# Causal masking for the row maximum of the last query tile moved from the tensor engine to a fused vector-engine instruction

A Trainium2 kernel in raw Bass, reviewed for correctness before it was run.

## The reference

~~~python
import numpy as np
import jax
import jax.numpy as jnp
def _softmax(x, axis=-1):
    return jax.nn.softmax(x, axis=axis)
def _gelu(x):
    return jax.nn.gelu(x, approximate=True)
def _silu(x):
    return jax.nn.silu(x)
def _sigmoid(x):
    return jax.nn.sigmoid(x)
def _layernorm(x, axis=-1, eps=1e-05):
    m = jnp.mean(x, axis=axis, keepdims=True)
    v = jnp.var(x, axis=axis, keepdims=True)
    return (x - m) / jnp.sqrt(v + eps)
def _scatter_add(tgt, idx, src, axis=0):
    return tgt.at[idx].add(src)
def _segment_sum(src, seg, n):
    return jax.ops.segment_sum(src, seg, n)
kernel_name = 'mk_seq_postln_d1_jaxref_r8_f984d6'
def setup_inputs(seed: int=0):
    np.random.seed(seed)
    _w = jnp.asarray
    def _L0_attn_setup():
        import jax, jax.numpy as jnp
        import numpy as np
        B, T, C = (2, 256, 128)
        NH = 16
        HD = C // NH
        def build_alibi_bias(n_head, max_len):
            slopes = jnp.arange(1, n_head + 1, dtype=jnp.float32) / n_head
            ar = jnp.arange(max_len, dtype=jnp.float32)
            return slopes[:, None, None] * (ar[None, None, :] - ar[None, :, None])
        key = jax.random.key(seed)
        ks = jax.random.split(key, 7)
        s = 0.02
        return {'x': jax.random.normal(ks[0], (B, T, C), dtype=jnp.float32), 'q_w': jax.random.normal(ks[1], (C, C), dtype=jnp.float32) * s, 'q_b': jnp.zeros((C,), dtype=jnp.float32), 'kv_w': jax.random.normal(ks[2], (C, 2 * C), dtype=jnp.float32) * s, 'kv_b': jnp.zeros((2 * C,), dtype=jnp.float32), 'o_w': jax.random.normal(ks[3], (C, C), dtype=jnp.float32) * s, 'o_b': jnp.zeros((C,), dtype=jnp.float32)}
    _L0_attn_in = _L0_attn_setup()
    def _L0_ffn_setup():
        import jax, jax.numpy as jnp
        import numpy as np
        TOP_K = 2
        def _ffn(x, gw, uw, dw):
            return jax.nn.silu(x @ gw.T) * (x @ uw.T) @ dw.T
        key = jax.random.key(seed)
        ks = jax.random.split(key, 8)
        w = lambda k, shape: jax.random.normal(k, shape, jnp.float32) * 0.02
        return dict(x=jax.random.normal(ks[0], (4, 256, 128), jnp.float32), gate_w=w(ks[1], (8, 128)), expert_gate=w(ks[2], (8, 352, 128)), expert_up=w(ks[3], (8, 352, 128)), expert_down=w(ks[4], (8, 128, 352)), shared_gate=w(ks[5], (352, 128)), shared_up=w(ks[6], (352, 128)), shared_down=w(ks[7], (128, 352)))
    _L0_ffn_in = _L0_ffn_setup()
    _d = {'L0_attn_x': _L0_attn_in['x'], 'L0_attn_q_w': _L0_attn_in['q_w'], 'L0_attn_q_b': _L0_attn_in['q_b'], 'L0_attn_kv_w': _L0_attn_in['kv_w'], 'L0_attn_kv_b': _L0_attn_in['kv_b'], 'L0_attn_o_w': _L0_attn_in['o_w'], 'L0_attn_o_b': _L0_attn_in['o_b'], 'L0_ffn_gate_w': _L0_ffn_in['gate_w'], 'L0_ffn_expert_gate': _L0_ffn_in['expert_gate'], 'L0_ffn_expert_up': _L0_ffn_in['expert_up'], 'L0_ffn_expert_down': _L0_ffn_in['expert_down'], 'L0_ffn_shared_gate': _L0_ffn_in['shared_gate'], 'L0_ffn_shared_up': _L0_ffn_in['shared_up'], 'L0_ffn_shared_down': _L0_ffn_in['shared_down']}
    _x0 = _d['L0_attn_x']
    _d['L0_attn_x'] = jax.random.normal(jax.random.fold_in(jax.random.key(seed), 1), (16, 512, 128), dtype=_x0.dtype)
    del _x0
    return _d
def reference(L0_attn_x, L0_attn_q_w, L0_attn_q_b, L0_attn_kv_w, L0_attn_kv_b, L0_attn_o_w, L0_attn_o_b, L0_ffn_gate_w, L0_ffn_expert_gate, L0_ffn_expert_up, L0_ffn_expert_down, L0_ffn_shared_gate, L0_ffn_shared_up, L0_ffn_shared_down):
    def _L0_attn_ref(x, q_w, q_b, kv_w, kv_b, o_w, o_b):
        import jax, jax.numpy as jnp
        import numpy as np
        B, T, C = (2, 256, 128)
        NH = 16
        HD = C // NH
        def build_alibi_bias(n_head, max_len):
            slopes = jnp.arange(1, n_head + 1, dtype=jnp.float32) / n_head
            ar = jnp.arange(max_len, dtype=jnp.float32)
            return slopes[:, None, None] * (ar[None, None, :] - ar[None, :, None])
        Bx, Tx, Cx = x.shape
        q = (x @ q_w + q_b).reshape(Bx, Tx, NH, HD).transpose(0, 2, 1, 3)
        kv = (x @ kv_w + kv_b).reshape(Bx, Tx, 2, NH, HD).transpose(2, 0, 3, 1, 4)
        k, v = (kv[0], kv[1])
        att = jnp.einsum('bhqd,bhkd->bhqk', q, k) * (1.0 / np.sqrt(HD))
        att = att + build_alibi_bias(NH, Tx)[None]
        causal = jnp.tril(jnp.ones((Tx, Tx), dtype=bool))
        att = jnp.where(causal[None, None], att, -jnp.inf)
        att = jax.nn.softmax(att, axis=-1)
        y = jnp.einsum('bhqk,bhkd->bhqd', att, v)
        y = y.transpose(0, 2, 1, 3).reshape(Bx, Tx, Cx)
        return y @ o_w + o_b
    def _L0_ffn_ref(x, gate_w, expert_gate, expert_up, expert_down, shared_gate, shared_up, shared_down):
        import jax, jax.numpy as jnp
        import numpy as np
        TOP_K = 2
        def _ffn(x, gw, uw, dw):
            return jax.nn.silu(x @ gw.T) * (x @ uw.T) @ dw.T
        B, S, H = x.shape
        xf = x.reshape(-1, H)
        T = xf.shape[0]
        E = expert_gate.shape[0]
        shared = _ffn(xf, shared_gate, shared_up, shared_down)
        logits = xf @ gate_w.T
        probs = jax.nn.softmax(logits, axis=-1)
        topw, topi = jax.lax.top_k(probs, TOP_K)
        topw = topw / (topw.sum(-1, keepdims=True) + 1e-20)
        comb = jnp.zeros((T, E), xf.dtype).at[jnp.arange(T)[:, None], topi].add(topw)
        def body(acc, ws):
            gw, uw, dw, wcol = ws
            return (acc + _ffn(xf, gw, uw, dw) * wcol[:, None], None)
        routed, _ = jax.lax.scan(body, jnp.zeros_like(xf), (expert_gate, expert_up, expert_down, comb.T))
        return (shared + routed).reshape(B, S, H)
    x = L0_attn_x
    x = _layernorm(x + _L0_attn_ref(x, L0_attn_q_w, L0_attn_q_b, L0_attn_kv_w, L0_attn_kv_b, L0_attn_o_w, L0_attn_o_b), axis=-1)
    x = _layernorm(x + _L0_ffn_ref(x, L0_ffn_gate_w, L0_ffn_expert_gate, L0_ffn_expert_up, L0_ffn_expert_down, L0_ffn_shared_gate, L0_ffn_shared_up, L0_ffn_shared_down), axis=-1)
    return x
_drawn_inputs = setup_inputs
def setup_inputs(seed=0):
    import zlib
    import numpy as np
    out = dict(_drawn_inputs(seed))
    spreads = {'L0_attn_q_b': (0.0, 0.8), 'L0_attn_kv_b': (0.0, 0.351), 'L0_attn_o_b': (0.0, 0.1)}
    factors = {'L0_attn_q_w': 8.0,
     'L0_ffn_gate_w': 8.0,
     'L0_ffn_expert_gate': 8.0,
     'L0_ffn_expert_up': 8.0,
     'L0_ffn_expert_down': 8.0,
     'L0_ffn_shared_gate': 5.908,
     'L0_ffn_shared_up': 5.853,
     'L0_ffn_shared_down': 5.877}
    for name, (base, spread) in spreads.items():
        noise = np.random.default_rng([zlib.crc32(name.encode()), seed]).standard_normal(out[name].shape)
        drawn = base * np.exp(spread * noise) if base else spread * noise
        out[name] = jnp.asarray(drawn.astype(out[name].dtype))
    for name, factor in factors.items():
        out[name] = (out[name] * factor).astype(out[name].dtype)
    return out
~~~

## The kernel before

This version passed the check below.

Parts that the change does not touch are left out, as marked.

~~~python
from contextlib import ExitStack
import concourse.bass as bass
import numpy as np
from concourse import mybir
F32 = mybir.dt.float32
BF16 = mybir.dt.bfloat16
F32R = mybir.dt.float32r
I32 = mybir.dt.int32
U16 = mybir.dt.uint16
ALU = mybir.AluOpType
ACT = mybir.ActivationFunctionType
AX = mybir.AxisListType
P = 128
B, T, C = 16, 512, 128
NH, HD = 16, 8
QT = T // P
NTILE = B * QT
QUAD = 4
NQUAD = NH // QUAD
UNITS = 10
SB, MB = 3, 3
SEQ_UNITS = NQUAD * UNITS
MAXB = 40
PARTS = 3
ROW_TILES, ROWS, SLOTS = 2, 64, 8
Q_PARTS = (0, 1, 2, 0, 1, 0)
K_PARTS = (0, 0, 0, 1, 1, 2)
ORDERS = ROWS // HD
LOADS = 2 * len(Q_PARTS) + 1
PROD = len(Q_PARTS)
EXTRA = (ORDERS - PROD) * HD
BIAS_ROWS = 4
MAX_AT_ROW = 0
BIAS_ROW = PARTS
CUT_ROW = BIAS_ROW + BIAS_ROWS
CUT = 64
STACKS = 3
STACK_ROWS_IN = 16 * (2 * (ORDERS - PROD) - 1)
VW = 32
SCALE = 1.0 / float(np.sqrt(HD))
NEG = -1.0e38
EPS = 1e-5
def bf16_bits(a):
    return (np.ascontiguousarray(a, np.float32).view(np.uint32) >> np.uint32(16)).astype(np.uint16)
def place_of(h):
    return h % ROW_TILES, h // ROW_TILES
def rows_of(h, count):
    tile, slot = place_of(h)
    return slice(ROWS * tile, ROWS * tile + count), slot
# ... lines 50 to 63 left out
    k[MAX_AT_ROW:MAX_AT_ROW + PARTS] = 1
    block = np.arange(T) // CUT
    for r in range(T // CUT - 1):
        q[CUT_ROW + r] = block == r
        k[CUT_ROW + r] = np.where(block > r, NEG, 0)
    assert CUT_ROW + T // CUT - 1 <= EXTRA
    return tuple(bf16_bits(a.reshape(ORDERS - PROD, HD, SLOTS, ROW_TILES, T).transpose(0, 3, 1, 2, 4)
                           .reshape(ORDERS - PROD, ROW_TILES * HD, SLOTS, T)) for a in (q, k))
def causal_constants():
    row, col = np.arange(P)[:, None] % ROWS, np.arange(P)[None, :]
    half = np.stack([col == row, col == row + ROWS], axis=1).astype(np.float32)
    later = np.where(col[:, 0:CUT] > row, NEG, 0).astype(np.float32)
    return bf16_bits(half), bf16_bits(np.stack([later, later], axis=1))
def max_stage(n):
    return 2 if n < 10 else 1
class Step:
    def __init__(self, number, parity, every):
        self.number, self.parity, self.every = number, parity, every
    def has(self, off):
        return self.every or 0 <= self.number + off < B
    def chained(self):
        return 0 <= self.number - 1 < B - 1
    def first(self, off):
        return not self.every and self.number + off == 0
    def at(self, off, per_seq, done):
# ... lines 89 to 91 left out
    def par(self, off):
        return (self.parity + off) % 2
    def stack(self, off):
        return (self.number + off) % STACKS
    def loaded(self, off):
# ... lines 97 to 102 left out
    return QUAD + hh, 0 if kt == 1 else 3 * P, T - kt * P
KEY_TILES = (0, 1, 3, 2)
NEEDS = (QUAD, 2 * QUAD, 2 * QUAD, UNITS)
def max_blocks(n):
    quad, m = divmod(n, 10)
    if m < QUAD:
        return [(quad * QUAD + (m ^ 1), 3, 0)]
    if m < 2 * QUAD:
        h = quad * QUAD + (m - QUAD ^ 1)
        return [(h, 0, 0), (h, 2, P)]
    h = quad * QUAD + (m + 1) % 2
    return [(h, 1, 0), (h + 2, 1, 2 * P)]
DIAGONAL = (slice(3, 4), slice(0, 4, 3), slice(1, 4, 2))
MAX_AT = (10, 20, 30, 0)
PLACES = {
    "PE": {0: "xt", 1: "pv0", 3: "q", 4: "pv1", 6: "pv2", 7: "k", 8: "pv3", 10: "y0", 12: "pv0 y1", 13: "pv1", 14: "pv2",
        16: "y2", 17: "pv3 y3", 19: "v", 20: "pv0 yn", 23: "o", 24: "pv1", 25: "pv2 rt", 26: "pv3", 30: "pv0", 32: "m",
        33: "pv1", 34: "pv2", 35: "x1t", 36: "pv3", 37: "lg"},
    "ACT": {0: "xt", 3: "q", 7: "k", 8: "keep", 13: "qr", 14: "kr", 16: "keep", 20: "yn", 25: "keep", 28: "ln0", 29: "ln1",
        30: "ln2", 31: "m", 33: "mr ln3", 35: "x1t", 37: "keep"},
    "POOL": {10: "res", 11: "qr", 15: "kr", 23: "rstd"},
    "DVE": {4: "qs", 8: "ks", 10: "y0", 12: "y1", 15: "y2", 16: "y3", 18: "v", 23: "o", 25: "rt", 31: "m", 33: "mr", 37: "lg"},
}
def plan(engine, g):
    in_order = []
# ... lines 128 to 131 left out
ROUTE_AT = 9
SCATTER_AT = (10, 13)
READERS = {
# ... lines 135 to 140 left out
STAGE = {"xt": 2, "q": 2, "k": 2, "qs": 2, "ks": 2, "qr": 2, "kr": 2, "v": 1, "m": 1, "mr": 1, "yn": -1, "o": -1, "ln0": -1, "ln1": -1, "ln2": -1, "ln3": -1, "x1t": -1, "lg": -1,
         "rt": 0, "y0": -1, "y1": -1, "y2": -1, "y3": -1}
BANK_ORDER = [j for g in range(NQUAD) for j in plan("PE", g) if j in READERS]
# ... lines 144 to 155 left out
NE = 8
F = 352
FCH = [(j, min(P, F - j)) for j in range(0, F, P)]
NCH = len(FCH)
TURN = 4
CHUNKS = 2
CT = NTILE // CHUNKS
GROUPS = CHUNKS * NE
CSLOT = 2 * CT + NE - 1
ZEROED = -(-CSLOT * CHUNKS // B) * B // CHUNKS
NSLOT = CHUNKS * CSLOT
RW = C + 1
def routing(dve, S, keep, c, prefix):
# ... lines 169 to 206 left out
    after()
    dve.tensor_tensor(chosen[:], one[0][:], one[1][:], ALU.add).then_inc(S["chosen"], 1)
    yield "chosen"
    dve.wait_ge(S["prefix_ps"], 2)
# ... lines 211 to 243 left out
    dve.tensor_tensor(place[:], prefix[:, 0:CT * NE].rearrange("p (t e) -> p t e", e=NE),
                      running[:].rearrange("p e t -> p t e"), ALU.add).then_inc(S["placed"], 1)
    yield
    dve.wait_ge(S["placed"], 1)
# ... lines 248 to 263 left out
                            in_=keep["x1"][:, c * CT + t, :], in_offset=None).then_inc(done, 16)
def attention(nc, io, dram, keep):
    with ExitStack() as ctx:
        def sb(name, shape, dt=F32):
            return ctx.enter_context(nc.sbuf_tensor(name, shape, dt))
        def ps(name, cols=T):
            return ctx.enter_context(nc.psum_tensor(name, [P, cols], F32))
        def sem(name):
            return ctx.enter_context(nc.semaphore(name))
        ident = keep["ident"]
        halves = sb("halves", [P, 2, P], BF16)
        causal = sb("causal", [P, 2, CUT], BF16)
        zeros = sb("zeros", [P, RW])
        wkv_in = sb("wkv_in", [P, 2 * C])
        wq = sb("wq", [P, C])
        wq_scaled = sb("wq_scaled", [P, C])
        wk = wkv_in[:, 0:C]
        wo, ob, gw = keep["wo"], keep["ob"], keep["gw"]
        qb = sb("qb", [P, 1])
        qb_scaled = sb("qb_scaled", [P, 1])
        kb = sb("kb", [P, 1])
        vb = sb("vb", [P, C])
        xin = [sb(f"xin{n}", [P, QT, C]) for n in range(2)]
        xT = [sb(f"xT{n}", [P, T]) for n in range(2)]
        qstack = [sb(f"qstack{n}", [P, SLOTS, T], BF16) for n in range(STACKS)]
# ... lines 289 to 320 left out
        S = {n: sem(n) for n in names}
        x_loaded = [S["x_loaded0"], S["x_loaded1"]]
        CONSTS, CONSTS_READY = 16 * 5, 7
# ... lines 324 to 332 left out
        with nc.Block() as block:
            @block.sync
            def _(sp):
# ... lines 336 to 355 left out
                def load_stack(st):
                    buffer, done = st.stack(2), stack_loaded[st.stack(2)]
                    if st.number + 2 >= STACKS:
                        sp.wait_ge(S["unit_ready"], st.at(2 - STACKS, SEQ_UNITS, SEQ_UNITS))
                    sp.dma_start(qstack[buffer][PROD:P:ORDERS, :, :].bitcast(U16), io["qstack_rows"][0]).then_inc(done, 16)
                    for w, part in ((0, 0), (1, 0), (0, 1), (0, 2), (1, 1), (1, 2)):
                        stack, order = ((qstack[buffer], Q_PARTS), (kstack[buffer], K_PARTS))[w]
                        sp.wait_ge(S[("qk_high", "qk_mid", "qk_low")[part]], st.at(2, 2, w + 1))
                        for n in range(len(order)):
                            if order[n] == part:
                                sp.dma_start(stack[n:P:ORDERS, :, :], parts[:, w, part, :]).then_inc(done, 16)
                def body(st):
                    if st.has(3):
# ... lines 369 to 379 left out
                    if st.has(0):
# ... lines 381 to 384 left out
                        sp.dma_start(dram["x_sorted"][chunk][turn // CHUNKS * rows:(turn // CHUNKS + 1) * rows, :]
                                     .rearrange("(n p) c -> p n c", p=P),
                                     zeros[:].unsqueeze(1).to_broadcast([P, rows // P, RW])).then_inc(S["rows_zeroed"], 16)
                    if st.first(2):
                        load_later()
# ... lines 390 to 409 left out
            def _(pe):
                pe.wait_ge(S["const_loaded"], CONSTS)
                def transposes(srcs, done):
                    for n, src in enumerate(srcs):
                        last = pe.transpose(misc[0:src.shape[1], n * P:(n + 1) * P], src, ident[:])
                    last.then_inc(S[done], 1)
                def job(st, name):
                    ready(pe, st, name)
# ... lines 418 to 420 left out
                    elif name in ("q", "k"):
# ... lines 422 to 424 left out
                        w = wq_scaled[:] if name == "q" else wk
                        pe.matmul(misc[:], w, xT[st.par(2)][:], start=True, stop=True).then_inc(S[name + "_ps"], 1)
                    elif name == "v":
                        for i in range(QT):
                            last = pe.matmul(misc[:, i * P:(i + 1) * P], xT[st.par(1)][:, i * P:(i + 1) * P],
                                             wkv_in[:, C:2 * C], start=True, stop=True)
                        last.then_inc(S["v_ps"], 1)
                    elif name == "m":
                        pe.wait_ge(S["rowmax_ready"], st.at(1, 1, 1))
# ... lines 434 to 443 left out
                    elif name == "o":
# ... lines 445 to 447 left out
                        for i in range(QT):
                            last = pe.matmul(misc[:, i * P:(i + 1) * P], ynT[:, i * P:(i + 1) * P], wo[:],
                                             start=True, stop=True)
                        last.then_inc(S["o_ps"], 1)
                    elif name == "rt":
                        pe.wait_ge(S["chosen"], 1)
# ... lines 454 to 456 left out
                        for n, ones in enumerate((keep["before"], keep["onesb"])):
                            pe.matmul(misc[:, n * CT * NE:(n + 1) * CT * NE], ones[:], tokens,
                                      start=True, stop=True).then_inc(S["prefix_ps"], 1)
                    elif name == "x1t":
                        pe.wait_ge(S["x1_done"], st.at(-1, QT, QT))
                        transposes([keep["x1"][:, (st.number - 1) * QT + i, 0:C] for i in range(QT)], "x1T_ps")
                    elif name == "lg":
                        pe.wait_ge(S["x1T_ready"], st.at(-1, 1, 1))
                        for i in range(QT):
                            last = pe.matmul(misc[:, i * 8:(i + 1) * 8], x1T[:, i * P:(i + 1) * P], gw[:],
                                             start=True, stop=True)
                        last.then_inc(S["lg_ps"], 1)
                def max_bank(st, n):
                    off = max_stage(n)
                    if n == 0:
                        if st.first(off):
                            pe.wait_ge(S["masks_loaded"], 48)
                        if st.number + off < STACKS:
                            pe.wait_ge(S[f"stack_rows_loaded{st.stack(off)}"], STACK_ROWS_IN)
                        pe.wait_ge(stack_loaded[st.stack(off)], st.loaded(off))
                    if n >= MB or not st.first(off):
                        pe.wait_ge(S["max_taken"], st.at(off, MAXB, n - MB + 1))
                    bank = maxed[st.at(off, MAXB, n) % MB]
                    q, ks = qstack[st.stack(off)], kstack[st.stack(off)]
                    blocks, kind = max_blocks(n), n % 10 // QUAD
                    first = True
                    for h, i, col in blocks:
                        rows, slot = rows_of(h, ROWS)
                        pe.matmul(bank[:, col:col + (i + 1) * P], q[rows, slot, i * P:(i + 1) * P],
                                  ks[rows, slot, 0:(i + 1) * P], start=first, stop=False, skip_group_check=True)
                        first = False
                    rows = rows_of(blocks[0][0], ROWS)[0]
                    diagonal = bank[:].rearrange("p (j c t) -> p j c t", c=P // CUT, t=CUT)[:, DIAGONAL[kind]]
                    for half in range(P // CUT):
                        done = pe.matmul(diagonal[:, :, half, :], halves[rows, half, :], causal[rows, 0:1 if kind == 0 else 2, :],
                                         start=False, stop=half == 1, skip_group_check=True)
                    done.then_inc(S["max_ready"], 1)
                def unit(st, g, u):
                    n = UNITS * g + u
                    if n == 0:
                        pe.wait_ge(S["max_rows"], st.at(0, 48, 48))
                    if n >= SB or not st.first(0):
                        pe.wait_ge(S["exp_done"], st.at(0, SEQ_UNITS, n - SB + 1))
                    q, ks = qstack[st.stack(0)], kstack[st.stack(0)]
                    for hh in range(QUAD):
                        for kt in range(QT):
                            at, col, width = segment(hh, kt)
                            if at == u:
                                rows, slot = rows_of(g * QUAD + hh, ROWS)
                                last = pe.matmul(scores[st.at(0, SEQ_UNITS, n) % SB][:, col:col + width],
                                                 ks[rows, slot, kt * P:(kt + 1) * P],
                                                 q[rows, slot, kt * P:T], start=True, stop=True)
                    last.then_inc(S["unit_ready"], 1)
                def weighted(st, off, g, k):
                    if k == 0:
# ... lines 512 to 522 left out
                    if k == QT - 1:
                        last.then_inc(S["pv_ready"], 1)
                def body(st):
                    for g in range(NQUAD):
# ... lines 527 to 538 left out
            def _(act):
                def copy(out, in_, done, scale=1.0):
                    act.activation(out, in_, ACT.Copy, scale=scale).then_inc(S[done], 1)
                def job(st, name):
                    if name == "xt":
# ... lines 544 to 547 left out
                    elif name in ("q", "k"):
                        w = "qk".index(name)
                        act.wait_ge(S[name + "_ps"], st.at(2, 1, 1))
                        if not st.first(2):
                            act.wait_ge(stack_loaded[st.stack(1)], st.loaded(1))
                        act.activation(parts[:, w, 0, :], misc[:], ACT.Identity, bias=(qb_scaled, kb)[w][:, 0:1]).then_inc(S["qk_high"], 1)
                    elif name in ("qr", "kr"):
# ... lines 555 to 570 left out
                    elif name[0:2] == "ln":
                        i = int(name[2])
                        act.wait_ge(S["rstd_ready"], st.at(-1, 4, 4))
                        act.activation(keep["x1"][:, (st.number - 1) * QT + i, 0:C], x1_tiles[:, i, :], ACT.Identity,
                                       bias=shift[:, i:i + 1], scale=rstd[:, i:i + 1]).then_inc(S["x1_done"], 1)
                    elif name == "x1t":
                        act.wait_ge(S["x1T_ps"], st.at(-1, 1, 1))
                        copy(x1T[:], misc[:], "x1T_ready")
                def body(st):
                    for g in range(NQUAD):
                        off, pg = (0, g - 1) if g else (-1, NQUAD - 1)
                        for item in plan("ACT", g):
# ... lines 583 to 588 left out
                                               scores[st.at(0, SEQ_UNITS, UNITS * g + u) % SB][:], ACT.Exp).then_inc(S["exp_done"], 1)
                            elif item == "keep":
                                if not st.has(off):
                                    continue
                                act.wait_ge(S["pv_ready"], st.at(off, 4, pg + 1))
                                if st.every or st.number + off >= 2:
                                    act.wait_ge(S["y_ps"], st.at(off - 2, 4, 4))
                                copy(yraw[st.par(off)][:, pg, :], pv[:], "y_kept")
                            elif item in STAGE and has_job(st.number, item):
                                job(st, item)
                act.dma_start(halves[:].bitcast(U16), io["halves"]).then_inc(S["masks_loaded"], 16)
                act.dma_start(causal[:].bitcast(U16), io["causal"]).then_inc(S["masks_loaded"], 16)
                act.dma_start(vb[:], io["kv_b"][C:2 * C].unsqueeze(0).to_broadcast([P, C])).then_inc(S["masks_loaded"], 16)
                act.wait_ge(S["const_loaded"], CONSTS)
                act.activation(qb_scaled[:], qb[:], ACT.Copy, scale=SCALE).then_inc(S["const_ready"], 1)
                act.activation(wq_scaled[:], wq[:], ACT.Copy, scale=SCALE).then_inc(S["const_ready"], 1)
                act.wait_ge(S["const_ready"], CONSTS_READY)
                act.wait_ge(x_loaded[0], 16)
                for stack, rows in ((qstack[0], io["qstack_rows"]), (kstack[0], io["kstack_rows"])):
                    for e in range(ORDERS - PROD):
                        if e or stack is kstack[0]:
                            act.dma_start(stack[PROD + e:P:ORDERS, :, :].bitcast(U16), rows[e]) \
                                .then_inc(S["stack_rows_loaded0"], 16)
                steps(act, body)
            @block.gpsimd
            def _(pool):
                pool.memset(zeros[:], 0.0).then_inc(S["zeros_set"], 1)
                pool.memset(minus_half[:], -0.5).then_inc(S["const_ready"], 1)
                pool.memset(eps[:], EPS).then_inc(S["const_ready"], 1)
# ... lines 618 to 637 left out
                def body(st):
                    for g in range(NQUAD):
                        for item in plan("POOL", g):
# ... lines 641 to 655 left out
                            elif item == "rstd" and st.chained():
# ... lines 657 to 659 left out
                                pool.tensor_tensor(var_eps[:].unsqueeze(2), mean_var[:, :, 1:2], eps[:].unsqueeze(2),
                                                   ALU.add).then_inc(S["rstd_ready"], 1)
                                pool.tensor_tensor(minus_mean[:].unsqueeze(2), zeros[:, 0:QT].unsqueeze(2), mean_var[:, :, 0:1],
                                                   ALU.subtract).then_inc(S["rstd_ready"], 1)
# ... lines 664 to 668 left out
                            elif item == "res" and st.chained():
# ... lines 670 to 672 left out
                                pool.tensor_tensor(xres[:], xres[:], ob[:].unsqueeze(1).to_broadcast([P, QT, C]),
                                                   ALU.add).then_inc(S["res_biased"], 1)
                pool.wait_ge(S["const_ready"], CONSTS_READY)
                steps(pool, body)
                pool.wait_ge(S["x_scattered"], 32 * CT)
            @block.vector
            def _(dve):
                for n in range(2):
                    dve.memset(vaug[n][:], 0.0).then_inc(S["vaug_zeroed"], 1)
                dve.memset(maxB[:], NEG).then_inc(S["const_ready"], 1)
                dve.wait_ge(S["vaug_zeroed"], 2)
                for n in range(2):
                    dve.memset(vaug[n][:, :, :, HD:HD + 1], 1.0).then_inc(S["const_ready"], 1)
                dve.wait_ge(S["const_loaded"], CONSTS)
                dve.wait_ge(S["const_ready"], CONSTS_READY)
                def job(st, name):
                    if name in ("qs", "ks"):
                        w = "qk".index(name[0])
                        dve.wait_ge(S["qk_high"], st.at(2, 2, w + 1))
                        if not st.first(2):
                            dve.wait_ge(S["qk_low"], st.at(1, 2, w + 1))
                        dve.scalar_tensor_tensor(rest[w][:], misc[:], (qb_scaled, kb)[w][:, 0:1], parts[:, w, 0, :],
                                                 ALU.add, ALU.subtract).then_inc(S["qk_split"], 1)
                    elif name == "v":
                        dve.wait_ge(S["v_ps"], st.at(1, 1, 1))
                        if st.first(1):
                            dve.wait_ge(S["masks_loaded"], 48)
                        if st.every or st.number + 1 >= 2:
                            dve.wait_ge(S["pv_ready"], st.at(-1, 4, 4))
                        dve.tensor_tensor(vaug[st.par(1)][:, :, :, 0:HD],
                                          misc[:].rearrange("p (i h d) -> p i h d", h=NH, d=HD),
                                          vb[:].rearrange("p (h d) -> p h d", d=HD).unsqueeze(1).to_broadcast([P, QT, NH, HD]),
                                          ALU.add).then_inc(S["v_ready"], 1)
                    elif name == "m":
                        dve.wait_ge(S["m_high"], st.at(1, 2, 1))
                        if not st.first(1):
                            dve.wait_ge(S["m_high"], st.at(0, 2, 2))
                        dve.scalar_tensor_tensor(mrest[:], misc[0:NH * QT, 0:P], -1.0, mparts[:, 0, :],
                                                 ALU.mult, ALU.subtract).then_inc(S["m_rest"], 1)
# ... lines 712 to 716 left out
                    elif name[0] == "y" and name[1] != "n":
# ... lines 718 to 723 left out
                        view = misc[:].rearrange("p (h c) -> p h c", c=VW)
                        dve.reciprocal(rsum[:].unsqueeze(2), view[:, :, HD:HD + 1]).then_inc(S["y_normed"], 1)
                        dve.wait_ge(S["y_normed"], st.at(-1, 8, 2 * i + 1))
                        dve.tensor_tensor(ynorm[:, i], view[:, :, 0:HD], rsum[:].unsqueeze(2).to_broadcast([P, NH, HD]),
                                          ALU.mult).then_inc(S["y_normed"], 1)
                    elif name == "o":
# ... lines 730 to 733 left out
                        dve.tensor_tensor(x1_tiles[:].rearrange("p i c -> p (i c)"), misc[:],
                                          xres[:].rearrange("p i c -> p (i c)"), ALU.add).then_inc(S["z_ready"], 1)
                        dve.wait_ge(S["z_ready"], st.at(-1, 1, 1))
                        for i in range(QT):
# ... lines 738 to 745 left out
                        dve.wait_ge(S["lg_ps"], st.at(-1, 1, 1))
                        dve.tensor_copy(keep["logits"][:, bass.ds((st.number - 1) * QT, QT), :],
                                        misc[:, 0:QT * 8].rearrange("p (i e) -> p i e", e=8)).then_inc(S["logits_kept"], 1)
                route = routing(dve, S, keep, 0, misc)
                def route_some(st, n):
                    if st.number == ROUTE_AT:
                        if n == 0:
                            dve.wait_ge(S["logits_kept"], CT // QT)
                            dve.wait_ge(S["late_loaded"], 96)
                            dve.wait_ge(S["routing_set"], 2)
                        if n < 12 or n >= 30:
                            next(route, None)
                def take_max(st, n):
                    dve.wait_ge(S["max_ready"], st.at(max_stage(n), MAXB, n + 1))
                    tile, slot = place_of(max_blocks(n)[0][0])
                    h = tile * SLOTS + slot
                    best = rowmax[st.par(max_stage(n))]
                    if n == 0 and not st.first(2):
                        dve.wait_ge(S["rowmax_ready"], st.at(1, 1, 1))
                        if st.has(0):
                            dve.wait_ge(S["m_ps"], st.at(0, 1, 1))
                    bank = maxed[st.at(max_stage(n), MAXB, n) % MB][:]
                    if n % 10 < QUAD:
                        out, keys = best[:, h, 3:4], bank.unsqueeze(1)
                    elif n % 10 < 2 * QUAD:
                        out, keys = maxB[:, h, :, :].rearrange("p a b -> p (a b)")[:, QT - 2:], bank.rearrange("p (j t) -> p j t", t=P)
                    else:
                        out, keys = best[:, h:h + 2, 1], bank.rearrange("p (j t) -> p j t", t=2 * P)
                    dve.tensor_reduce(out, keys, AX.X, ALU.max).then_inc(S["max_taken"], 1)
                    if n < MAXB - 1:
                        return
                    dve.wait_ge(S["max_taken"], st.at(1, MAXB, MAXB))
                    dve.tensor_reduce(best[:, :, 0:QT - 1:2], maxB[:], AX.X, ALU.max).then_inc(S["rowmax_ready"], 1)
                def body(st):
                    at = [0]
                    for g in range(NQUAD):
                        for item in plan("DVE", g):
# ... lines 783 to 796 left out
SHARED, ROUTED = "shared", "routed"
LOAD, TURNED, HIDDEN, DOWN = 5, 2, -2, -3
NORM_LAG = 7
MTURN = 8
HELD = 6
PARTED = NCH * CT // QT
KINDS = [SHARED] * PARTED + [ROUTED] * NSLOT + [SHARED] * PARTED
WHICH = [*range(PARTED), *range(NSLOT), *range(PARTED, 2 * PARTED)]
STEPS = range(-LOAD, len(KINDS) - DOWN + NORM_LAG + 14)
MIX = ((PARTED + CSLOT + 24, 3, 2), (PARTED + NSLOT + 6, 3, 4))
SPLIT_AT = 8
YTURN = 27
CHOOSE_AT = 17
WRITES_FROM = 21
LAST = {"yn": 0, "o": 2, "ln": 4, "lg": 6, "prefix": 10}
WRITES_A_STEP, NORM_TAKES, TOKENS_A_STEP = 1.55, 0.7, 0.92
# ... lines 813 to 846 left out
def experts(nc, io, dram, keep):
    with ExitStack() as ctx:
        def sb(name, shape, dt=F32):
            return ctx.enter_context(nc.sbuf_tensor("e_" + name, shape, dt))
        def ps(name):
            return ctx.enter_context(nc.psum_tensor("e_" + name, [P, T], F32))
        def sem(name):
            return ctx.enter_context(nc.semaphore("e_" + name))
# ... lines 855 to 910 left out
        S = {n: sem(n) for n in names}
# ... lines 912 to 916 left out
        CONSTS, EXPERTS_IN = 16, 16 * 4
        def split_at(step):
            return divmod(step - SPLIT_AT, 2) if 0 <= step - SPLIT_AT < 2 * NE else None
        with nc.Block() as block:
            @block.vector
            def _(dve):
# ... lines 923 to 928 left out
                def last_norm(i):
                    view = x_ps[i % 2][:].rearrange("p (h c) -> p h c", c=VW)
                    dve.wait_ge(S["last_ps"], i + 1)
                    if i:
                        dve.wait_ge(S["last_normed"], 2 * i)
                    dve.reciprocal(last_sum[:].unsqueeze(2), view[:, :, HD:HD + 1]).then_inc(S["last_normed"], 1)
                    dve.wait_ge(S["last_normed"], 2 * i + 1)
                    dve.tensor_tensor(last_y[:, i], view[:, :, 0:HD], last_sum[:].unsqueeze(2).to_broadcast([P, NH, HD]),
                                      ALU.mult).then_inc(S["last_normed"], 1)
                def last_chain(step):
                    if step == LAST["o"]:
                        dve.wait_ge(S["last_ps"], QT + 2)
                        dve.wait_ge(S["last_rows_done"], 1)
                        dve.tensor_tensor(last_x[:].rearrange("p i c -> p (i c)"), x_ps[1][:],
                                          last_in[:].rearrange("p i c -> p (i c)"), ALU.add).then_inc(S["last_x_done"], 1)
                        dve.wait_ge(S["last_x_done"], 1)
                        for i in range(QT):
# ... lines 946 to 1246 left out
            def _(act):
# ... lines 1248 to 1252 left out
                for step in STEPS:
# ... lines 1254 to 1271 left out
                    if kind:
# ... lines 1273 to 1275 left out
                        rows, cols = (slice(0, FCH[n % NCH][1]), T) if kind == SHARED else (slice(0, P), F)
                        act.activation(gate[step % 2][rows, 0:cols], gate_ps[step % 2][rows, 0:cols], ACT.Silu).then_inc(S["silu_done"], 1)
                    kind, n = tile_at(step + TURNED)
                    if kind == ROUTED:
# ... lines 1280 to 1293 left out
                    if kind == ROUTED:
                        slot = n % YTURN
                        act.wait_ge(S["y_ready"], n + 1)
                        if n >= YTURN:
                            act.wait_ge(y_stored[slot], 16 * (n // YTURN))
                        act.activation(ys[:, slot, :], y_ps[:, 0:C], ACT.Copy).then_inc(S["y_taken"], 1)
                    for turn in turns_at(step):
                        tile = mixed_at(turn, NORM_LAG - 1)
                        if tile is not None:
# ... lines 1303 to 1306 left out
                            act.activation(result[:, tile % TURN, :], mixed[:, slot, :], ACT.Identity, bias=shifted[:, slot:slot + 1],
                                           scale=rstd[:, slot:slot + 1]).then_inc(S["result_ready"], 1)
            @block.gpsimd
            def _(pool):
# ... lines 1311 to 1318 left out
                def last_chain(step):
                    if step == LAST["yn"]:
                        pool.wait_ge(S["last_loaded"], 16)
                        pool.tensor_tensor(last_in[:], last_in[:], keep["ob"][:].unsqueeze(1).to_broadcast([P, QT, C]),
                                           ALU.add).then_inc(S["last_rows_done"], 1)
                    elif step == LAST["o"]:
                        pool.wait_ge(S["last_x_done"], 1 + 2 * QT)
                        pool.tensor_tensor(last_var[:].unsqueeze(2), last_mean[:, :, 1:2], half_eps[:, 0, :].unsqueeze(2),
                                           ALU.add).then_inc(S["last_rows_done"], 1)
                        pool.wait_ge(S["last_rows_done"], 2)
                        pool.tensor_tensor(last_rstd[:], last_var[:], half_eps[:, 1, :],
                                           ALU.pow).then_inc(S["last_rows_done"], 1)
                    elif step == LAST["ln"]:
                        pool.wait_ge(S["last_x_done"], 1 + 3 * QT)
                        pool.tensor_copy(x1[:, last, 0:C], last_x[:]).then_inc(S["last_rows_done"], 1)
                        pool.wait_ge(S["last_rows_done"], 4)
                writes = writes_by_step()
                def scatter_tokens(n):
                    choice, t = divmod(n, CT)
                    if t == 0:
                        if choice == 0:
                            pool.wait_ge(S["places"], 1)
                        else:
                            pool.wait_ge(S["x_scattered"], 16 * CT)
                        pool.tensor_copy(x1[:, CT:NTILE, C:RW], keep["ids"][:, choice, CT:NTILE].unsqueeze(2)).then_inc(S["ids_set"], 1)
                        pool.wait_ge(S["ids_set"], choice + 1)
                    scatter(pool, keep, dram, 1, t, choice, S["x_scattered"])
                def scatter_result(n):
# ... lines 1347 to 1349 left out
                    pool.indirect_dma_start(out=dram["y_tokens"][n // CSLOT],
                                            out_offset=bass.IndirectOffsetOnAxis(ap=row_i[:, n:n + 1], axis=0),
                                            in_=ys[:, slot, :], in_offset=None, bounds_check=2 * CT * P - 1,
                                            oob_is_err=False).then_inc(y_stored[slot], 16)
                for step in STEPS:
                    last_chain(step)
# ... lines 1356 to 1367 left out
                    for turn in turns_at(step):
                        quad = quad_at(turn, 1)
                        if quad is not None:
                            four = slice(quad % 2 * QT, quad % 2 * QT + QT)
                            pool.wait_ge(S["aggregated"], QT * (quad + 1))
                            pool.tensor_tensor(var_eps[:, four].unsqueeze(2), mean_var[:, four, 1:2], half_eps[:, 0, :].unsqueeze(2),
                                               ALU.add).then_inc(S["stats_ready"], 1)
                            pool.tensor_tensor(minus_mean[:, four].unsqueeze(2), half_eps[:, 2, :].unsqueeze(2), mean_var[:, four, 0:1],
                                               ALU.subtract).then_inc(S["stats_ready"], 1)
# ... lines 1377 to 1380 left out
                                               ALU.pow).then_inc(S["rstd_ready"], 1)
                            pool.wait_ge(S["rstd_ready"], quad + 1)
                            pool.tensor_tensor(shifted[:, four], minus_mean[:, four], rstd[:, four],
                                               ALU.mult).then_inc(S["shift_ready"], 1)
_INPUTS = {"x": "L0_attn_x", "q_w": "L0_attn_q_w", "q_b": "L0_attn_q_b", "kv_w": "L0_attn_kv_w", "kv_b": "L0_attn_kv_b",
           "o_w": "L0_attn_o_w", "o_b": "L0_attn_o_b", "gate_w": "L0_ffn_gate_w", "expert_gate": "L0_ffn_expert_gate",
           "expert_up": "L0_ffn_expert_up", "expert_down": "L0_ffn_expert_down", "shared_gate": "L0_ffn_shared_gate",
           "shared_up": "L0_ffn_shared_up", "shared_down": "L0_ffn_shared_down"}
def constants():
    q, k = stack_constants()
    before, rank, slot_row, ids = routing_constants()
    eye = np.eye(P, dtype=np.float32)
    halves, causal = causal_constants()
    return {"ident": eye, "halves": halves, "causal": causal, "qstack_rows": q,
            "kstack_rows": k, "before": before, "rank": rank, "slot_row": slot_row, "ids": ids}
def laid_out(a):
    kv = [(a["kv_w"][:, 0:C], a["kv_w"][:, C:]), (a["kv_b"][0:C], a["kv_b"][C:])]
    kv_w, kv_b = (np.concatenate([by_place(k), v], axis=-1) for k, v in kv)
    into = [np.concatenate([a["expert_" + n], a["shared_" + n][None]]).transpose(2, 0, 1) for n in ("gate", "up")]
    down = np.zeros((NE + 1, C, NCH * P), np.float32)
    down[:, :, 0:F] = np.concatenate([a["expert_down"], a["shared_down"][None]])
    down = down.reshape(NE + 1, C, NCH, P).transpose(3, 0, 2, 1)
    a = {n: v for n, v in a.items() if not n.startswith(("expert_", "shared_"))}
    a |= {"w_in": np.ascontiguousarray(np.stack(into, axis=2)), "w_down": np.ascontiguousarray(down)}
    return a | {"q_w": by_place(a["q_w"]), "q_b": by_place(a["q_b"]), "kv_w": kv_w, "kv_b": kv_b}
def build(nc, io):
    dram = {"out": io["out"],
            "x_sorted": [nc.dram_tensor(f"x_sorted{c}", (ZEROED * P, RW), F32).ap() for c in range(CHUNKS)],
            "x1T": nc.dram_tensor("x1T_all", (B, P, T), F32).ap(),
            "y_tokens": [nc.dram_tensor(f"y_tokens{c}", (2 * CT * P, C), F32).ap() for c in range(CHUNKS)]}
    with ExitStack() as ctx:
        def sb(name, shape, dt=F32):
            return ctx.enter_context(nc.sbuf_tensor(name, shape, dt))
# ... lines 1414 to 1428 left out
def kernel(**inputs):
# ... lines 1430 to 1433 left out
    io = {n: nc.dram_tensor("in_" + n, a.shape, mybir.dt.from_np(a.dtype), kind="ExternalInput").ap()
          for n, a in arrays.items()}
    io["out"] = nc.dram_tensor("out", (B * T, C), F32, kind="ExternalOutput").ap()
# ... lines 1437 to 1440 left out
~~~

## The change

For the last 128-query tile of each head, the mask of the row-maximum pass was added in PSUM by two extra matmuls against `halves` and `causal`. The change leaves one matmul per such bank and loads an fp32 mask `last_mask` of the full 512-key width. The vector engine then adds the mask and takes the maximum in one `tensor_tensor_reduce`, whose `accum_out` goes straight into the row-maximum table. This takes work off the tensor engine and keeps the three-bank hand-off between the two engines as it was.

~~~diff
--- before.py
+++ after.py
@@ -72,9 +72,11 @@
 def causal_constants():
     row, col = np.arange(P)[:, None] % ROWS, np.arange(P)[None, :]
     half = np.stack([col == row, col == row + ROWS], axis=1).astype(np.float32)
     later = np.where(col[:, 0:CUT] > row, NEG, 0).astype(np.float32)
-    return bf16_bits(half), bf16_bits(np.stack([later, later], axis=1))
+    last = np.zeros((P, T), np.float32)
+    last[:, T - P:] = np.where(col > np.arange(P)[:, None], NEG, 0)
+    return bf16_bits(half), bf16_bits(np.stack([later, later], axis=1)), last
 def max_stage(n):
     return 2 if n < 10 else 1
 class Step:
     def __init__(self, number, parity, every):
@@ -111,9 +113,9 @@
         h = quad * QUAD + (m - QUAD ^ 1)
         return [(h, 0, 0), (h, 2, P)]
     h = quad * QUAD + (m + 1) % 2
     return [(h, 1, 0), (h + 2, 1, 2 * P)]
-DIAGONAL = (slice(3, 4), slice(0, 4, 3), slice(1, 4, 2))
+DIAGONAL = (None, slice(0, 4, 3), slice(1, 4, 2))
 MAX_AT = (10, 20, 30, 0)
 PLACES = {
     "PE": {0: "xt", 1: "pv0", 3: "q", 4: "pv1", 6: "pv2", 7: "k", 8: "pv3", 10: "y0", 12: "pv0 y1", 13: "pv1", 14: "pv2",
         16: "y2", 17: "pv3 y3", 19: "v", 20: "pv0 yn", 23: "o", 24: "pv1", 25: "pv2 rt", 26: "pv3", 30: "pv0", 32: "m",
@@ -272,8 +274,10 @@
             return ctx.enter_context(nc.semaphore(name))
         ident = keep["ident"]
         halves = sb("halves", [P, 2, P], BF16)
         causal = sb("causal", [P, 2, CUT], BF16)
+        last_mask = sb("last_mask", [P, T])
+        summed = sb("summed", [P, T])
         zeros = sb("zeros", [P, RW])
         wkv_in = sb("wkv_in", [P, 2 * C])
         wq = sb("wq", [P, C])
         wq_scaled = sb("wq_scaled", [P, C])
@@ -469,17 +473,22 @@
                 def max_bank(st, n):
                     off = max_stage(n)
                     if n == 0:
                         if st.first(off):
-                            pe.wait_ge(S["masks_loaded"], 48)
+                            pe.wait_ge(S["masks_loaded"], 64)
                         if st.number + off < STACKS:
                             pe.wait_ge(S[f"stack_rows_loaded{st.stack(off)}"], STACK_ROWS_IN)
                         pe.wait_ge(stack_loaded[st.stack(off)], st.loaded(off))
                     if n >= MB or not st.first(off):
                         pe.wait_ge(S["max_taken"], st.at(off, MAXB, n - MB + 1))
                     bank = maxed[st.at(off, MAXB, n) % MB]
                     q, ks = qstack[st.stack(off)], kstack[st.stack(off)]
                     blocks, kind = max_blocks(n), n % 10 // QUAD
+                    if kind == 0:
+                        h, i, col = blocks[0]
+                        rows, slot = rows_of(h, ROWS)
+                        pe.matmul(bank[:], q[rows, slot, i * P:], ks[rows, slot, :], start=True, stop=True).then_inc(S["max_ready"], 1)
+                        return
                     first = True
                     for h, i, col in blocks:
                         rows, slot = rows_of(h, ROWS)
                         pe.matmul(bank[:, col:col + (i + 1) * P], q[rows, slot, i * P:(i + 1) * P],
@@ -487,9 +496,9 @@
                         first = False
                     rows = rows_of(blocks[0][0], ROWS)[0]
                     diagonal = bank[:].rearrange("p (j c t) -> p j c t", c=P // CUT, t=CUT)[:, DIAGONAL[kind]]
                     for half in range(P // CUT):
-                        done = pe.matmul(diagonal[:, :, half, :], halves[rows, half, :], causal[rows, 0:1 if kind == 0 else 2, :],
+                        done = pe.matmul(diagonal[:, :, half, :], halves[rows, half, :], causal[rows, :, :],
                                          start=False, stop=half == 1, skip_group_check=True)
                     done.then_inc(S["max_ready"], 1)
                 def unit(st, g, u):
                     n = UNITS * g + u
@@ -597,8 +606,9 @@
                             elif item in STAGE and has_job(st.number, item):
                                 job(st, item)
                 act.dma_start(halves[:].bitcast(U16), io["halves"]).then_inc(S["masks_loaded"], 16)
                 act.dma_start(causal[:].bitcast(U16), io["causal"]).then_inc(S["masks_loaded"], 16)
+                act.dma_start(last_mask[:], io["last_mask"]).then_inc(S["masks_loaded"], 16)
                 act.dma_start(vb[:], io["kv_b"][C:2 * C].unsqueeze(0).to_broadcast([P, C])).then_inc(S["masks_loaded"], 16)
                 act.wait_ge(S["const_loaded"], CONSTS)
                 act.activation(qb_scaled[:], qb[:], ACT.Copy, scale=SCALE).then_inc(S["const_ready"], 1)
                 act.activation(wq_scaled[:], wq[:], ACT.Copy, scale=SCALE).then_inc(S["const_ready"], 1)
@@ -695,9 +705,9 @@
                                                  ALU.add, ALU.subtract).then_inc(S["qk_split"], 1)
                     elif name == "v":
                         dve.wait_ge(S["v_ps"], st.at(1, 1, 1))
                         if st.first(1):
-                            dve.wait_ge(S["masks_loaded"], 48)
+                            dve.wait_ge(S["masks_loaded"], 64)
                         if st.every or st.number + 1 >= 2:
                             dve.wait_ge(S["pv_ready"], st.at(-1, 4, 4))
                         dve.tensor_tensor(vaug[st.par(1)][:, :, :, 0:HD],
                                           misc[:].rearrange("p (i h d) -> p i h d", h=NH, d=HD),
@@ -754,8 +764,9 @@
                             dve.wait_ge(S["late_loaded"], 96)
                             dve.wait_ge(S["routing_set"], 2)
                         if n < 12 or n >= 30:
                             next(route, None)
+                dve.wait_ge(S["masks_loaded"], 64)
                 def take_max(st, n):
                     dve.wait_ge(S["max_ready"], st.at(max_stage(n), MAXB, n + 1))
                     tile, slot = place_of(max_blocks(n)[0][0])
                     h = tile * SLOTS + slot
@@ -765,10 +776,12 @@
                         if st.has(0):
                             dve.wait_ge(S["m_ps"], st.at(0, 1, 1))
                     bank = maxed[st.at(max_stage(n), MAXB, n) % MB][:]
                     if n % 10 < QUAD:
-                        out, keys = best[:, h, 3:4], bank.unsqueeze(1)
-                    elif n % 10 < 2 * QUAD:
+                        dve.tensor_tensor_reduce(out=summed[:], in0=bank, in1=last_mask[:], scale=1.0, scalar=NEG, op0=ALU.add,
+                                                 op1=ALU.max, accum_out=best[:, h, 3:4]).then_inc(S["max_taken"], 1)
+                        return
+                    if n % 10 < 2 * QUAD:
                         out, keys = maxB[:, h, :, :].rearrange("p a b -> p (a b)")[:, QT - 2:], bank.rearrange("p (j t) -> p j t", t=P)
                     else:
                         out, keys = best[:, h:h + 2, 1], bank.rearrange("p (j t) -> p j t", t=2 * P)
                     dve.tensor_reduce(out, keys, AX.X, ALU.max).then_inc(S["max_taken"], 1)
@@ -1389,10 +1402,10 @@
 def constants():
     q, k = stack_constants()
     before, rank, slot_row, ids = routing_constants()
     eye = np.eye(P, dtype=np.float32)
-    halves, causal = causal_constants()
-    return {"ident": eye, "halves": halves, "causal": causal, "qstack_rows": q,
+    halves, causal, last_mask = causal_constants()
+    return {"ident": eye, "halves": halves, "causal": causal, "last_mask": last_mask, "qstack_rows": q,
             "kstack_rows": k, "before": before, "rank": rank, "slot_row": slot_row, "ids": ids}
 def laid_out(a):
     kv = [(a["kv_w"][:, 0:C], a["kv_w"][:, C:]), (a["kv_b"][0:C], a["kv_b"][C:])]
     kv_w, kv_b = (np.concatenate([by_place(k), v], axis=-1) for k, v in kv)
~~~

## The check

The check is the build for the chip, then a run in the instruction-level simulator with its race detector on. The run must end, and the outputs must be finite and agree with the reference within bounds. The ways it can end:

A. it passes
B. a data race: two accesses to the same memory (SBUF, PSUM or DRAM) that nothing orders, a PSUM bank conflict among them
C. a semaphore race: a wait that different increments can meet, or an increment or clear that is not ordered with a wait and can change what the wait sees
D. deadlock or hang: instructions wait on each other for ever, whether the build finds the cycle, the simulator stops, or the run times out
E. NaN or inf turns up in an output or on the way
F. wrong values: finite, but they differ from the reference by more than the check allows
G. a read of memory that was never written or still holds another tile's data, or an access out of bounds
H. the build refuses the kernel: no space, an operand or instruction that the hardware rules do not allow, or a check of the builder such as low-precision accumulation
I. the chip stops the program with an error

## The review, before the run

**Scratch `summed` (least trust).** The new instruction has two outputs: the wanted `accum_out=best[:, h, 3:4]` and the elementwise `out=summed[:]`. `summed` is one `[P, T]` buffer. No instruction reads it, but every kind-0 take writes all of it.

Kind 0 is `n % 10 < QUAD`, so four takes follow one another in each group of ten, for example n = 10, 11, 12, 13. Before each, the vector engine waits only on `max_ready` at n+1, which the tensor engine raises. The tensor engine's own wait is `st.at(off, MAXB, n - MB + 1)` with MB = 3. Matmul n therefore needs takes up to n-3 only.

So take 13 is ordered behind take 10 through the semaphores, but take 11 is not ordered behind take 10, nor 12 behind 10 or 11. The DVE jobs of `PLACES` start at position 4 in group 0, so outside the step `ROUTE_AT` nothing that waits stands between takes 10 to 13. Program order is all that separates these overlapping writes.

The rest of the kernel does not rely on program order within the vector engine:
- Two overlapping memsets of `vaug` on this same engine are separated by `dve.wait_ge(S["vaug_zeroed"], 2)`, a pure write-after-write.
- `last_norm` waits on `last_normed` at `2 * i` before it overwrites `last_sum`.
- The first take of a sequence waits on `rowmax_ready` before `maxB` is reused.

The Trainium skill (VectorE: DVE Perf Modes) says the drain between vector instructions is not a visibility fence. Its measured case is read-after-write, so it supports the caution without proving this write pair. A detector that demands a semaphore edge will report `summed`. The old path had no such buffer, because its takes wrote disjoint slices of `best` and `maxB`.

**`last_mask`.** ACT issues its DMA ahead of any wait. Four DMAs now add 16 each to `masks_loaded`, and the waits shown are all 64. The vector engine waits before its first take, so the load is ordered. No cycle arises, since those DMAs depend on nothing.

**Bank hand-off.** There is one `max_ready` and one `max_taken` per n, as before: 40 per sequence. The early `return` in `take_max` cannot skip the final reduce, because n = 39 has 39 % 10 = 9. A bank is rewritten only after its take, so there is no PSUM conflict.

**`best` column 3.** Heads write disjoint elements. The `n == 0` guards still precede the write. The final reduce waits for all 40 takes before raising `rowmax_ready`.

**Matmul.** `q[rows, slot, 384:]` gives 128 stationary columns and `ks[rows, slot, :]` gives 512 moving columns, which is one full bank. `start=True, stop=True` overwrites it. It drops `skip_group_check`, while other kinds leave the same banks after partial-column groups; that is a small risk.

**Mask and numerics.** Row p is query 384+p, and keys 384+col with col > p get -1e38. Keys in later 64-key blocks already carry -1e38 from the cut rows, so the worst sum is about -2e38, inside fp32. The diagonal key stays unmasked, so the maximum is real. `scale=1.0` and `scalar=NEG` are neutral.

**Operands.** There is one PSUM input and one SBUF input. The Trainium skill (PSUM — Partial Sum Buffer) allows a VectorE instruction at most one PSUM tensor input, so this is legal. Both inputs are fp32 `[P, 512]` from partition 0, and `accum_out` is `[P, 1]`.

**Space.** The two new tensors cost 4 KiB per partition. The full allocation list is not shown, so overflow cannot be excluded, but it looks unlikely.

**`DIAGONAL[0] = None`.** Kind 0 returns before indexing it. The other kinds used both columns of `causal` before, so `causal[rows, :, :]` is unchanged for them.

Chances: A 24%, B 60%, C 2%, D 1%, E 1%, F 3%, G 1%, H 7%, I 1%.

Forecast: B.

## The result

The version failed with a data race.

~~~text
RaceCondition: Single-core race (core 0)
WRITE(summed) without proper synchronization with prior op WRITE(summed) which is DVE instruction #8, but this WRITE is only synchronized with DVE instructions through #7.
Prior Instruction I-11477 : DVE TENSOR_TENSOR_REDUCE_ADD_MAX wait:S[max_ready]>=1 out=[dt.float32@summed_set:[[512, 128], [1, 512]], dt.float32@rowmax0_set+35:[[64, 128], [1, 1]]] in=[dt.float32@maxed0_set:[[512, 128], [1, 512]], dt.float32@last_mask_set:[[512, 128], [1, 512]], -100000000000000000000000000000000000000, 1] isa_opcode=174 verify=True op_name=TENSOR_TENSOR_REDUCE_ADD_MAX rd1_en=True subdim=0 shape=CustomDveShape.TTSS imm2=0.0 row=1 perf_max=0 stateful=False 
Current Instruction I-11479 : DVE TENSOR_TENSOR_REDUCE_ADD_MAX wait:S[max_ready]>=2 out=[dt.float32@summed_set:[[512, 128], [1, 512]], dt.float32@rowmax0_set+3:[[64, 128], [1, 1]]] in=[dt.float32@maxed1_set:[[512, 128], [1, 512]], dt.float32@last_mask_set:[[512, 128], [1, 512]], -100000000000000000000000000000000000000, 1] isa_opcode=174 verify=True op_name=TENSOR_TENSOR_REDUCE_ADD_MAX rd1_en=True subdim=0 shape=CustomDveShape.TTSS imm2=0.0 row=1 perf_max=0 stateful=False 
~~~

## The repair

A later version passed the same check. Against the failing version:

~~~diff
--- before.py
+++ after.py
@@ -270,19 +270,19 @@
             return ctx.enter_context(nc.sbuf_tensor(name, shape, dt))
         def ps(name, cols=T):
             return ctx.enter_context(nc.psum_tensor(name, [P, cols], F32))
         def sem(name):
             return ctx.enter_context(nc.semaphore(name))
         ident = keep["ident"]
         halves = sb("halves", [P, 2, P], BF16)
         causal = sb("causal", [P, 2, CUT], BF16)
         last_mask = sb("last_mask", [P, T])
-        summed = sb("summed", [P, T])
+        summed = [sb(f"summed{n}", [P, T], BF16) for n in range(2)]
         zeros = sb("zeros", [P, RW])
         wkv_in = sb("wkv_in", [P, 2 * C])
         wq = sb("wq", [P, C])
         wq_scaled = sb("wq_scaled", [P, C])
         wk = wkv_in[:, 0:C]
         wo, ob, gw = keep["wo"], keep["ob"], keep["gw"]
         qb = sb("qb", [P, 1])
         qb_scaled = sb("qb_scaled", [P, 1])
         kb = sb("kb", [P, 1])
@@ -771,19 +771,21 @@
                     tile, slot = place_of(max_blocks(n)[0][0])
                     h = tile * SLOTS + slot
                     best = rowmax[st.par(max_stage(n))]
                     if n == 0 and not st.first(2):
                         dve.wait_ge(S["rowmax_ready"], st.at(1, 1, 1))
                         if st.has(0):
                             dve.wait_ge(S["m_ps"], st.at(0, 1, 1))
                     bank = maxed[st.at(max_stage(n), MAXB, n) % MB][:]
                     if n % 10 < QUAD:
-                        dve.tensor_tensor_reduce(out=summed[:], in0=bank, in1=last_mask[:], scale=1.0, scalar=NEG, op0=ALU.add,
+                        if n >= 2 or not st.first(max_stage(n)):
+                            dve.wait_ge(S["max_taken"], st.at(max_stage(n), MAXB, n - 1))
+                        dve.tensor_tensor_reduce(out=summed[n % 2][:], in0=bank, in1=last_mask[:], scale=1.0, scalar=NEG, op0=ALU.add,
                                                  op1=ALU.max, accum_out=best[:, h, 3:4]).then_inc(S["max_taken"], 1)
                         return
                     if n % 10 < 2 * QUAD:
                         out, keys = maxB[:, h, :, :].rearrange("p a b -> p (a b)")[:, QT - 2:], bank.rearrange("p (j t) -> p j t", t=P)
                     else:
                         out, keys = best[:, h:h + 2, 1], bank.rearrange("p (j t) -> p j t", t=2 * P)
                     dve.tensor_reduce(out, keys, AX.X, ALU.max).then_inc(S["max_taken"], 1)
                     if n < MAXB - 1:
                         return
~~~

## Which parts matter

Each of these was run through the same check:

- only the part of the repair at lines 780 to 780 (from `dve.tensor_tensor_reduce(out=summed[:], in0=bank, in1=last_mask[:], sc`) of the failing version: was refused by the build ("AssertionError: custom_op TENSOR_TENSOR_REDUCE_ADD_MAX: partition size mismatch: AP[0] has 512 partitions, AP[1] has 128 partitions /   line 804, in _: steps(dve, body) /   line 336, in steps: body(Step(n, n % 2, False))")

## Why

**The fault.** The new instruction writes two things. `accum_out=best[:, h, 3:4]` is wanted. `out=summed[:]` is a by-product that the instruction writes in full, into one buffer shared by every take with `n % 10 < QUAD`. Within a group of four such takes, the bank hand-off does not order a write behind the one before it.

**The two takes in the message.** The prior instruction waits for `max_ready` at 1, reads `maxed0` and writes `rowmax0` at offset 35. The current one waits for 2, reads `maxed1` and writes offset 3.
- Take n = 0: `max_blocks(0)` gives head 1. `place_of` gives tile 1, slot 0, so `h` is 8, and 8·4 + 3 = 35.
- Take n = 1: head 0 gives `h` = 0, and offset 3.

So these are the first two takes of the first sequence.

**Why no edge exists.** Take 1 waits only for `max_ready` at 2, which the tensor engine raises after matmul 1. That matmul would learn of earlier takes through `if n >= MB or not st.first(off):`. With n = 1, MB = 3 and the first sequence, the guard is false. Nothing that take 1 waits for therefore depends on take 0. That is the message: the prior write is DVE instruction #8, while the current write is synchronized only through #7.

Later takes have the same gap. Matmul n waits for n - 2 takes, so take n is behind take n - 3 at the latest. From `max_ready` alone, takes n - 1 and n - 2 stay unordered with it. The bank hand-off never needed more, since banks rotate over three buffers, but `summed` was a single buffer.

Before the change, takes wrote disjoint parts of `best` and `maxB`, so the pattern was sound.

**The repair.** Two pieces work together.
- `summed = [sb(f"summed{n}", [P, T], BF16) for n in range(2)]`, used as `summed[n % 2][:]`, means that the copy take n overwrites was last written by take n - 2 or an earlier take.
- `dve.wait_ge(S["max_taken"], st.at(max_stage(n), MAXB, n - 1))` asks for n - 1 finished takes of the sequence, so take n - 2 is complete. The guard skips only takes 0 and 1 of the first sequence, whose buffers are fresh.

By the arithmetic, neither suffices alone. Two buffers without the wait leave take 2 unordered behind take 0 in the first sequence. The wait at n - 1 with one buffer leaves take n unordered behind take n - 1. Neither case was run. One buffer with a wait for n takes should also order every pair, at the price of waiting for the previous take to finish (not run).

The run of the part at line 780 does not separate the two pieces. That part indexes `summed[n % 2][:]` while `summed` is still one `[P, T]` tensor, so the leading dimension became 512. The build refused it with `partition size mismatch: AP[0] has 512 partitions, AP[1] has 128 partitions`. It shows only that the new call needs the list.

The repair adds a real ordering edge. It protects no value, because nothing reads `summed`: the name is new in the change and appears only in its declaration and as `out`.

BF16 has no part in the ordering. Two bf16 buffers take 2 KiB per partition, the same as the one fp32 buffer. The mask, the 64-count waits and the single-matmul path remain in the passing version.

**Not settled.** The check stopped at the first pair, so how many later pairs would have been reported is not shown, and some of the lines that interleave takes with other DVE work are left out. Whether the accumulator sees the sum before or after rounding to bf16 is not shown either; the repaired version agreed with the reference within bounds.

## On a chip

Most likely only the checker objects: by the code, no instruction reads `summed`, so whichever write lands last cannot change an output, and the wanted maxima go to disjoint elements of `best`. The Trainium skill (VectorE: DVE Perf Modes) measures harm for an unsynchronised same-engine read-after-write; it gives no measurement for two overlapping writes, and no chip run is shown.

## The review in hindsight

The review was right in letter and place. The deciding step was to treat the unread output as a written buffer and ask what orders its writers: "No instruction reads it, but every kind-0 take writes all of it." It then computed the reach of the bank hand-off, "Matmul n therefore needs takes up to n-3 only", which by itself leaves adjacent takes without an edge.

It also looked for the convention that decides whether program order counts. The wait between overlapping `vaug` memsets, `dve.wait_ge(S["vaug_zeroed"], 2)`, is a write-after-write on the same engine and is evidence on that from the code.

One small flaw: its example was takes 10 to 13, where it had to argue from `PLACES` that no waiting job stands between them, while part of the interleaving code is left out. The first takes of the first sequence give a shorter proof. There `if n >= MB or not st.first(off)` is false, so matmul 1 waits for no take at all, and the race was reported at n = 0 and n = 1.

## What to carry to other kernels

When a plain reduction is replaced by a fused instruction that also writes an elementwise result, count that result as a buffer with its own writers, even if nothing reads it. Compare the number of copies of the scratch with how far back the existing waits reach: a hand-off over three banks orders a take behind the third take back and earlier ones, not behind the two just before it, which is too little for one or two scratch buffers. Program order on one engine did not satisfy the race detector for two overlapping writes; a semaphore wait reaching the previous writer of the same copy, with two copies, did.
